# A change to a kernel

A Trainium2 kernel in raw Bass. Each change is traced through the code before it is run; then its result is given, and at the end why.

## The inputs

From the reference program:

~~~python
kernel_name = 'mk_adj_ffn_d1_adj_r2_1af256'
~~~

The reference program's inputs, by name, type and shape:

~~~text
x: float32 [8192, 128]
adj: float32 [8192, 8192]
L0_gnn_gcn_w: float32 [128, 128]
L0_gnn_gcn_b: float32 [128]
L0_gnn_ln_g: float32 [128]
L0_gnn_ln_b: float32 [128]
L0_gnn_w_in: float32 [128, 512]
L0_gnn_conv_w: float32 [256, 4]
L0_gnn_conv_b: float32 [256]
L0_gnn_w_xp: float32 [256, 40]
L0_gnn_w_dt: float32 [8, 256]
L0_gnn_b_dt: float32 [256]
L0_gnn_A_log: float32 [256, 16]
L0_gnn_D_skip: float32 [256]
L0_gnn_w_out: float32 [256, 128]
L0_ffn_W1: float32 [128, 512]
L0_ffn_b1: float32 [512]
L0_ffn_Wg: float32 [512, 8]
L0_ffn_bg: float32 [8]
L0_ffn_Wd: float32 [8, 512, 128]
L0_ffn_bd: float32 [8, 128]
~~~

## The kernel

This version passes the check below. Parts that the changes do not touch are left out, as marked.

~~~python
from contextlib import ExitStack
import concourse.bass as bass
from concourse import mybir
P = 128
T = 512
SLOTS = 16
GROUP = 2
RING = 4
BC_RING = 4
EPS = 1e-5
TAPS = 4
EXPERTS = 8
PICKS = 4
FLUSH = 5
REC = 2 * P + 2
OUT_SLOTS = (0, 10, 11, 12)
EVEN = (2,) * SLOTS
# ... lines 18 to 23 left out
LEAD = {0: (4, 3, 3, 3, 3, 3), 1: (4, 3, 2), 2: (3, 3), 3: (4,)}
FRONT = {0: (6, 6, 7, 7, 8, 8, 9, 10, 11, 12, 12, 13, 14, 15, 15, 15),
# ... lines 26 to 36 left out
COLS = {}
# ... lines 38 to 43 left out
def gnn_mamba_moe(nc, x_rows, x_cols, adj, vecs, consts, sel, gcn_w, w_in, w_xp, w_dt, w_out, W1, Wg, Wd, bd, out):
    J = x_rows.shape[1]
    N = x_cols.shape[1]
    TILES = N // T
    GROUPS = J // GROUP
    BLOCKS = T // P
    BATCHES = TILES - 4
    SPACE = EXPERTS * 2048
    AREAS, PARTS = 4, 8
    assert TILES % 2 == 0 and TILES >= 6 and GROUPS % RING == 0 and GROUP * GROUPS == J
    with ExitStack() as ctx:
        def sb(name, shape, dt=F32):
            return ctx.enter_context(nc.sbuf_tensor(name, shape, dt))
        def bank(name, n=1):
# ... lines 58 to 68 left out
        negA = sb("negA", [P, 2, SLOTS])
# ... lines 70 to 78 left out
        soft = sb("soft", [P, 2, T])
        dt_sb = sb("dt_sb", [P, 2, 2, T])
        dtu_sb = sb("dtu_sb", [P, 2, T])
        low_sb = sb("low_sb", [40, T])
        rows_sb = sb("rows_sb", [2 * SLOTS, T])
        bc_ring = sb("bc_ring", [P, BC_RING, 2, T])
        bc_dram = nc.dram_tensor("bc_dram", (2, SLOTS, 2, T), F32)
# ... lines 86 to 88 left out
        state = sb("state", [P, 2, SLOTS])
        y_sum = sb("y_sum", [P, 2, T])
        y_gated = soft
        x_tile = sb("x_tile", [P, BLOCKS, P])
        xn_cols = soft[:, 0]
# ... lines 94 to 97 left out
        shift = sb("shift", [P, BLOCKS])
        logit = sb("logit", [P, BLOCKS, EXPERTS])
        pick = sb("pick", [P, BLOCKS, EXPERTS])
# ... lines 101 to 107 stand in the diff
        xn_rows, x1_rows = rec[:, :, :, 0:P], rec[:, :, :, P:2 * P]
# ... lines 109 to 115 stand in the diff
        place = sb("place", [P, BLOCKS, EXPERTS])
        dest = sb("dest", [P, BLOCKS], U32)
        dest_f = sb("dest_f", [P, BLOCKS])
# ... lines 119 to 123 left out
        cand = sb("cand", [P, EXPERTS, PICKS])
        left = sb("left", [P, EXPERTS, PICKS])
        chosen = sb("chosen", [P, PICKS, EXPERTS * PICKS])
# ... lines 127 to 132 stand in the diff
        got = sb("got", [P, 2, PICKS, REC])
        wd_ring = sb("wd_ring", [P, 2, PICKS, 4 * P + P // 2])
        bt_sb = sb("bt_sb", [P, T])
# ... lines 136 to 138 left out
        def carve(first, n):
            return late_[:, first:first + n]
        got_late = carve(0, 2 * PICKS * REC).rearrange("p (n j c) -> p n j c", n=2, j=PICKS)
# ... lines 142 to 150 left out
        ps_adj = bank("ps_adj")
        inject = bank("inject", 2)
        ps_f = bank("ps_f", 2)
        ps_y = bank("ps_y")
        ps_e = bank("ps_e", 2)
        x_flat = x_rows.rearrange("p j c -> (p j) c")
        def vec(name, j=0, n=1):
            first = COLS[name][0] + j
            return vec_sb[:, first:first + n]
# ... lines 160 to 163 left out
        def lane_of(f):
            return ((front_a, H3, ps_f), (bt_sb, H2, ps_e))[f % 2]
        def rows_of(f):
            return (got[:, 0], got[:, 1], got_late[:, 0], got_late[:, 1], got[:, 0])[f]
        def experts_of(f):
            return (wd_ring[:, 0], wd_ring[:, 1], wd_late, wd_ring[:, 0], wd_ring[:, 1])[f]
        def dense_bank(n):
            return (ps_adj[:, 0], inject[:, 0], inject[:, 1], ps_y[:, 0])[n]
        def over_halves(ap):
            return ap.unsqueeze(1).broadcast_to([P, 2, T])
        def over_experts(ap):
            return ap.unsqueeze(2).broadcast_to([P, BLOCKS, EXPERTS])
        def over_picks(ap):
            return ap.unsqueeze(2).broadcast_to([P, EXPERTS, PICKS])
        def over_turns(ap):
            return ap.rearrange("p e m -> p (e m)").unsqueeze(1).broadcast_to([P, PICKS, EXPERTS * PICKS])
        def cells(ap):
            return ap.rearrange("p b c -> p (b c)")
        def over_blocks(ap):
            return ap.unsqueeze(1).broadcast_to([P, BLOCKS, EXPERTS])
        PER = {}
        def sem(name, per=1):
            s = ctx.enter_context(nc.semaphore(name))
            PER[name] = per
            return s
        weights_in = sem("weights_in")
        node_in = [sem(f"node_in{n}") for n in range(8)]
# ... lines 191 to 197 stand in the diff
            sem("node_sum"), sem("node_cen"), sem("node_sq"), sem("node_var"), sem("node_ready"))
        node_ln, node_rstd = sem("node_ln"), sem("node_rstd")
        agg_ready, gcn_done, gcn_ready = sem("agg_ready"), sem("gcn_done"), sem("gcn_ready")
# ... lines 201 to 203 left out
        conv_first, conv_step = sem("conv_first", 2), sem("conv_step", 2 * (TAPS - 1))
        u_ready, dbc_done = sem("u_ready"), sem("dbc_done")
        rows_ready, low_ready, rows_out = sem("rows_ready"), sem("low_ready"), sem("rows_out", 16)
# ... lines 207 to 213 stand in the diff
        y_ready, wout_done, x_in, x1_ready = sem("y_ready"), sem("wout_done"), sem("x_in", 16), sem("x1_ready")
        stat_step = sem("stat_step", 2 * BLOCKS + 1)
        ln2_ready, rstd2_ready, xn_ready = sem("ln2_ready"), sem("rstd2_ready"), sem("xn_ready", BLOCKS)
        id_step = sem("id_step")
        xt_done, xt_ready = sem("xt_done"), sem("xt_ready")
# ... lines 219 to 225 stand in the diff
        o_ready = sem("o_ready", PICKS + 1)
        row_late, wd_late_in = [sem(f"row_late{f}") for f in range(FLUSH)], [sem(f"wd_late{f}") for f in range(FLUSH)]
        dense_in, coef_ready, coef_t_done, coef_t_ready = (
            sem("dense_in"), sem("coef_ready"), sem("coef_t_done"), sem("coef_t_ready"))
        base_done, unit_done, sum_step, last_out = sem("base_done"), sem("unit_done"), sem("sum_step"), sem("last_out")
        class Count:
            def __init__(self, eng, i):
                self.eng, self.i = eng, i
            def value(self, s, d, n):
                v = (self.i + d) * PER[s.name] + n
                return v if v > 0 else None
            def landed(self, pair, d, r):
                self.wait(pair[r], d, 16 * PICKS - 8 * PICKS * r)
            def wait(self, s, d, n):
                v = self.value(s, d, n)
                if v is not None:
                    self.eng.wait_ge(s, v)
        def stages(i):
            live = lambda k: 0 <= k < TILES
            return dict(adjacency=live(i + 2), front=live(i + 1), mamba=live(i), ffn=live(i - 1), scatter=live(i - 2),
                        batch=0 <= i - 4 < BATCHES, late=0 <= i - 5 < BATCHES)
        def bodies(eng, body):
            for i in range(-2, TILES):
                body(i, i % 2, **stages(i))
        def groups_at(i, s):
            found, tile = [], i + 1
            for table in (LEAD, MAIN):
                counts = table.get(i, () if table is LEAD else SHARE)
                if 0 <= tile < TILES and counts:
                    first = GROUPS - sum(counts) if table is LEAD else 0
                    at = first + sum(counts[:s])
# ... lines 257 to 259 left out
        def next_state(s, mamba, front):
            if s + 1 < SLOTS:
# ... lines 262 to 265 left out
        def _(sp):
            def small_weights():
                sp.wait_ge(pad_ready, 1)
                for dst, src in ((vec_sb[:], vecs), (const_sb[:], consts), (gcn_sb[:], gcn_w), (win_sb[:], w_in),
                                 (wxp_sb[:], w_xp), (wdt_sb[:], w_dt[0:40]), (wout_sb[:], w_out), (w1_sb[:], W1), (wg_sb[:, :, 0:EXPERTS], Wg),
                                 (H[0:EXPERTS, 0, 0:P], bd[0:EXPERTS, 0])):
                    sp.dma_start(dst, src).then_inc(weights_in, 16)
# ... lines 273 to 283 stand in the diff
                width = size * REC // P // PARTS
# ... lines 285 to 290 stand in the diff
                    sp.dma_start(dst[:, j], wd_rows.ap()[bass.ds(e, 1)].rearrange("a p n -> p (a n)")
                                 ).then_inc(done, 16)
            def body(i, p, adjacency, front, mamba, ffn, scatter, batch, late):
                c = Count(sp, i)
                q = 1 - p
                if i == TILES - 2:
                    sp.wait_ge(adj_used, GROUPS * TILES)
                    sp.dma_start(wd_dense, Wd).then_inc(dense_in, 16)
                    sp.dma_start(bd_cells, bd[0:BLOCKS * EXPERTS].rearrange("p b c -> p (b c)")).then_inc(dense_in, 16)
                for s in range(SLOTS):
                    for tile, g in groups_at(i, s):
                        dma = sp.dma_start(ring[:, g % RING], adj[tile, g])
# ... lines 303 to 308 left out
                    if i in (1, 2, 3):
                        k = SLOTS * (i - 1) + s
                        for n in range(AREAS * PARTS * k // (3 * SLOTS), AREAS * PARTS * (k + 1) // (3 * SLOTS)):
# ... lines 312 to 314 left out
                    if s == 0 and i == 4:
                        sp.wait_ge(table_in, 16 * 2 * EXPERTS)
# ... lines 317 to 340 stand in the diff
                sp.wait_ge(out_in[r], 16 * PICKS * ((BATCHES + FLUSH + 1 - r) // 2))
            sp.wait_ge(last_out, 16)
        @block.gpsimd
        def _(pool):
            def constant(dst, pattern, base, lanes):
# ... lines 346 to 352 stand in the diff
            constant(head[:], [[1, EXPERTS]], 0, 0)
# ... lines 354 to 365 stand in the diff
                    in_=rec[:, q, b], in_offset=None).then_inc(scat_in, 16)
            def scatter_out(r, j):
                nc.gpsimd.indirect_dma_start(
                    out=out, out_offset=bass.IndirectOffsetOnAxis(ap=out_at[:, r, j:j + 1], axis=0),
                    in_=o_sb[:, r, j], in_offset=None, bounds_check=N - 1, oob_is_err=False).then_inc(out_in[r], 16)
            def body(i, p, adjacency, front, mamba, ffn, scatter, batch, late):
# ... lines 372 to 377 stand in the diff
                    if scatter and s == 1:
                        if i - 2 < AREAS:
                            pool.wait_ge(zero_in[i - 2], 16 * PARTS)
# ... lines 381 to 400 stand in the diff
                            c.wait(inject_ready, d, t + 1)
                        c.wait(y_step, 0, s - 1)
# ... lines 403 to 408 stand in the diff
                        b = s - 1
                        scatter_rows(p, b)
# ... lines 411 to 439 stand in the diff
            part = J // 8
            for e in range(8):
                rows = slice(e * part, (e + 1) * part)
                act.dma_start(nodes[:, rows], x_rows[:, rows]).then_inc(node_in[e], 16)
# ... lines 444 to 468 left out
            def body(i, p, adjacency, front, mamba, ffn, scatter, batch, late):
                c = Count(act, i)
                q = 1 - p
                fast = ffn and not front
                f = FRONT.get(i, range(SLOTS))
                def keep_state(s):
                    for d, t, live in ((0, s - 1, mamba), (-1, SLOTS - 1, ffn)):
                        if live and (t >= 0 if d == 0 else s == 0):
                            c.wait(scan_ready, d, t + 1)
# ... lines 478 to 484 stand in the diff
                                                       scale=negA[:, h, t:t + 1])
                        exp.then_inc(decay_ready, 1)
                def fetch_rows(s):
                    for d, t in ((0, s + 2), (1, s + 2 - SLOTS)):
                        if (mamba if d == 0 else front) and 0 <= t < SLOTS:
                            if t == 0:
                                c.wait(rows_out, d, 16)
                            c.wait(hc_ready, d, t - BC_RING + 1)
                            act.dma_start(bc_ring[:, t % BC_RING],
                                          bc_dram.ap()[p if d == 0 else q, t:t + 1].broadcast_to([P, 2, T])
                                          ).then_inc(bc_in[t % BC_RING], 16)
                for s in range(SLOTS):
# ... lines 497 to 514 left out
                    if ffn and s == (2 if fast else 4):
# ... lines 516 to 520 left out
                    if ffn and s == (3 if fast else 5):
# ... lines 522 to 525 left out
                    if ffn and s == (4 if fast else 6):
# ... lines 527 to 550 left out
                    if s in (8, 11, 13) or fast and s == 5:
# ... lines 552 to 557 left out
                    if ffn and s == (5 if fast else 8):
# ... lines 559 to 562 left out
                    if front and s == f[8] or ffn and s == (5 if fast else 8):
# ... lines 564 to 572 left out
                    if batch and s == 10:
# ... lines 574 to 576 left out
                    if front and s == f[11]:
# ... lines 578 to 580 left out
                        for h in range(2):
                            c.wait(dt_done, 1, h + 1)
                            nc.scalar.activation(soft[:, h], ps_f[:, 1 - h], ACT.Abs, bias=vec("b_dt", h)
                                                 ).then_inc(abs_ready, 1)
                            nc.scalar.activation(dt_sb[:, q, h], ps_f[:, 1 - h], ACT.Relu, bias=vec("b_dt", h)
                                                 ).then_inc(relu_ready, 1)
                    if front and s == f[12]:
                        for h in range(2):
                            c.wait(abs_ready, 1, h + 1)
                            nc.scalar.activation(soft[:, h], soft[:, h], ACT.Exp, scale=-1.0).then_inc(exp_ready, 1)
                        for h in range(2):
                            c.wait(exp_ready, 1, h + 1)
                            nc.scalar.activation(soft[:, h], soft[:, h], ACT.Ln, bias=1.0).then_inc(soft_ready, 1)
                    if ffn and s == (7 if fast else 13):
                        c.wait(gate_step, -1, 4)
                        nc.scalar.activation(expo[:], logit[:], ACT.Exp).then_inc(expo_ready, 1)
                    if batch and s in (11, 13):
                        if s == 11:
                            c.wait(by_done, -5, PICKS)
# ... lines 600 to 604 left out
                    if not (s in (8, 11, 13) or fast and s == 5):
                        exp_decay(s)
                    fetch_rows(s)
                    if ffn and s == (6 if fast else 10):
                        logit_columns(c, front)
            bodies(act, body)
            def columns(f):
                c = Count(act, BATCHES + f)
                cols, _, bank = lane_of(f)
                c.wait(bt_done, 0, 1)
                c.wait(bh_done, -2, 4)
                nc.scalar.copy(cols[:], bank[:, 0]).then_inc(bt_ready, 1)
            def gelu(f, ks):
                c = Count(act, BATCHES + f)
                _, hid, bank = lane_of(f)
                c.wait(by_done, -2, PICKS)
                for k in ks:
                    c.wait(bh_done, 0, k + 1)
                    nc.scalar.activation(hid[:, k], bank[:, 1 - k % 2], ACT.Gelu, bias=vec("b1", k)
                                         ).then_inc(bh_ready, 1)
            c = Count(act, TILES)
# ... lines 626 to 652 left out
            for f in (3, 4):
                columns(f)
                gelu(f, (0, 1))
# ... lines 656 to 669 stand in the diff
            def rows(ap, e):
                return ap[:, e * part:(e + 1) * part].unsqueeze(2).broadcast_to([P, part, P])
            for e in range(10):
                if e < 8:
# ... lines 674 to 677 left out
                    nc.vector.scalar_tensor_tensor(out=block_, in0=rows(row_sum, e), scalar=-1.0 / P, in1=block_,
                                                   op0=ALU.mult, op1=ALU.add).then_inc(node_cen, 1)
# ... lines 680 to 683 left out
                if e >= 2:
                    block_ = nodes[:, (e - 2) * part:(e - 1) * part]
                    dve.wait_ge(node_rstd, e - 1)
                    nc.vector.tensor_tensor(block_, block_, rows(row_rstd, e - 2), ALU.mult).then_inc(node_ready, 1)
# ... lines 688 to 693 left out
            nc.vector.tensor_scalar_mul(rest, rest, 1.0 / EXPERTS).then_inc(part_step, 1)
            for n in range(3):
                dve.wait_ge(part_step, 2 * n + 1)
                nc.vector.tensor_copy(bd_parts[:, n], rest).then_inc(part_step, 1)
# ... lines 698 to 710 stand in the diff
                after(1)
                nc.vector.scalar_tensor_tensor(out=has[:], in0=cand[:], scalar=float(EXPERTS * (1 if flush else P)),
                                               in1=over_picks(tail[:]), op0=ALU.add, op1=ALU.is_le
                                               ).then_inc(mark, 1)
                after(2)
                nc.vector.tensor_tensor_scan(cells(order[:]), unit_row[:], cells(has[:]), 0.0, ALU.mult, ALU.add
                                             ).then_inc(mark, 1)
                after(3)
                nc.vector.tensor_tensor(order[:], order[:], has[:], ALU.mult).then_inc(mark, 1)
                after(4)
                nc.vector.tensor_tensor(chosen[:], over_turns(order[:]), turn[:], ALU.is_equal).then_inc(mark, 1)
                nc.vector.scalar_tensor_tensor(out=left[:], in0=order[:], scalar=float(PICKS), in1=has[:],
                                               op0=ALU.is_le, op1=ALU.mult).then_inc(mark, 1)
                after(5)
                nc.vector.tensor_tensor(weigh[:], chosen[:], over_turns(cand[:]), ALU.mult).then_inc(mark, 1)
                after(6)
                nc.vector.reduce_sum(taken[:], left[:], AX).then_inc(mark, 1)
                after(7)
                nc.vector.reduce_sum(first_f[:, 0], weigh[:], AX).then_inc(mark, 1)
                after(8)
# ... lines 731 to 737 stand in the diff
                nc.vector.tensor_scalar(row_at[:, r], row_at[:, r], SPACE - 1, None, ALU.bitwise_and
                                        ).then_inc(mark, 1)
                if flush:
# ... lines 741 to 760 stand in the diff
                                                   scalar=rows[:, j, 2 * P:2 * P + 1], in1=rows[:, j, P:2 * P],
                                                   op0=ALU.mult, op1=ALU.add).then_inc(o_ready, 1)
            def destinations(c, d):
                c.wait(rank_done, d, 1)
                c.wait(scat_in, d - 1, 16 * BLOCKS)
                counts = ps_y[:, 0, 0:BLOCKS * EXPERTS].rearrange("p (b e) -> p b e", b=BLOCKS)
                nc.vector.tensor_tensor(place[:], counts, over_blocks(tail[:]), ALU.add).then_inc(dest_step, 1)
                c.wait(dest_step, d, 1)
                nc.vector.tensor_tensor(place[:], place[:], pick_bf[:], ALU.mult).then_inc(dest_step, 1)
# ... lines 770 to 774 left out
                nc.vector.tensor_scalar(dest[:], dest[:], SPACE - 1, None, ALU.bitwise_and
                                        ).then_inc(dest_step, 1)
                nc.vector.tensor_tensor(tail[:], ps_y[:, 0, BLOCKS * EXPERTS:(BLOCKS + 1) * EXPERTS], tail[:],
                                        ALU.add).then_inc(dest_step, 1)
            def residual(c, q):
                c.wait(wout_done, -1, 1)
                c.wait(x_in, -1, 16)
                c.wait(scat_in, -3, 16 * BLOCKS)
                nc.vector.tensor_tensor(x1_rows[:, q], ps_y[:, 0].rearrange("p (b c) -> p b c", b=BLOCKS),
                                        x_tile[:], ALU.add).then_inc(x1_ready, 1)
# ... lines 785 to 788 left out
                nc.vector.tensor_scalar_add(id_col[:, q], id_col[:, q], float(2 * T)).then_inc(id_step, 1)
                for b in range(BLOCKS):
                    nc.vector.bn_aggr(moments[:, b], stats[:, b]).then_inc(stat_step, 1)
            def norm_shift(c):
                c.wait(rstd2_ready, -1, 1)
                c.wait(xn_ready, -2, BLOCKS)
                nc.vector.scalar_tensor_tensor(out=shift[:], in0=moments[:, :, 0], scalar=-1.0, in1=rstd2[:],
                                               op0=ALU.mult, op1=ALU.mult).then_inc(stat_step, 1)
            def gated(c, q):
                t = SLOTS - 1
                c.wait(hc_ready, -1, t + 1)
                c.wait(y_step, -1, t)
                nc.vector.tensor_tensor(y_sum[:], y_sum[:], h_c[:, t % 2], ALU.add).then_inc(y_step, 1)
                c.wait(y_step, -1, SLOTS)
                nc.vector.tensor_tensor(y_gated[:], y_sum[:], z_sb[:, q], ALU.mult).then_inc(y_ready, 1)
            def logits_below_max(c):
# ... lines 805 to 809 left out
                nc.vector.tensor_tensor(logit[:], logit[:], over_blocks(vec("bg", 0, EXPERTS)), ALU.add
# ... lines 811 to 816 left out
            def probability(c, q):
                c.wait(gate_step, -1, 4)
                nc.vector.scalar_tensor_tensor(out=pick[:], in0=logit[:], scalar=0.0,
                                               in1=over_blocks(vec("desc", 0, EXPERTS)), op0=ALU.is_ge,
                                               op1=ALU.mult).then_inc(gate_step, 1)
# ... lines 822 to 831 left out
            def body(i, p, adjacency, front, mamba, ffn, scatter, batch, late):
                c = Count(dve, i)
                q = 1 - p
                fast = ffn and not front
                f = FRONT.get(i, range(SLOTS))
                for s in range(SLOTS):
                    if mamba:
# ... lines 839 to 842 left out
                        for h in range(2):
                            scan = nc.vector.tensor_tensor_scan(hidden[:, s % 2, h], decay[:, s % 2, h],
                                                                inject[:, h], state[:, h, s:s + 1],
                                                                ALU.mult, ALU.add)
# ... lines 847 to 849 left out
                    if fast and s == 9:
                        destinations(c, -1)
                        c.wait(ctrl_step, -4, 13)
                        control(c, 0, 2, True)
                    if batch and s == 1:
                        c.wait(dest_step, -2, 6)
                        c.wait(ctrl_step, -5, 13)
                        c.landed(row_in, -6, p)
                        c.landed(wd_in, -6, p)
                        control(c, -4, p, False)
                    if ffn and s == (1 if fast else 3):
                        residual(c, q)
                    if ffn and s == (3 if fast else 4):
                        norm_shift(c)
# ... lines 864 to 873 stand in the diff
                        c.wait(hc_ready, 0, 1)
                        c.wait(u_ready, 0, 1)
                        c.wait(y_ready, 0, 0)
                        for h in range(2):
                            step = nc.vector.scalar_tensor_tensor(
                                out=y_sum[:, h], in0=u_sb[:, h], scalar=vec("D", h), in1=h_c[:, 0, h],
                                op0=ALU.mult, op1=ALU.add)
                        step.then_inc(y_step, 1)
                    if mamba and s > 1:
                        c.wait(hc_ready, 0, s)
                        c.wait(y_step, 0, s - 1)
                        nc.vector.tensor_tensor(y_sum[:], y_sum[:], h_c[:, (s - 1) % 2], ALU.add).then_inc(y_step, 1)
                    if front and s == f[7]:
                        for k in range(1, TAPS):
                            for h in range(2):
# ... lines 889 to 892 left out
                                nc.vector.scalar_tensor_tensor(
                                    out=u_sb[:, h], in0=conv_in[:, h, k:k + T], scalar=vec("conv_w", TAPS * h + k),
                                    in1=u_sb[:, h], op0=ALU.mult, op1=ALU.add).then_inc(conv_step, 1)
                    if ffn and s == (7 if fast else 12):
                        logits_below_max(c)
                    if ffn and s == (8 if fast else 14):
                        probability(c, q)
                    if batch and s == 15:
                        c.landed(row_in, -4, p)
# ... lines 902 to 908 stand in the diff
                    for d, t in next_state(s, mamba, front):
                        c.wait(dtu_ready, d, 1)
                        c.wait(bc_in[t % BC_RING], d, 16 * (t // BC_RING + 1))
                        c.wait(scan_ready, d, t)
                        nc.vector.tensor_tensor(inject[:], dtu_sb[:], over_halves(bc_ring[:, t % BC_RING, 0]),
# ... lines 914 to 924 stand in the diff
                for n in range(4):
                    e = 4 * half + n
                    at = 1 + 9 * b + e
# ... lines 928 to 931 left out
                    else:
                        acc = odd_sum if e % 2 else sums[:, b]
                        step = nc.vector.scalar_tensor_tensor(out=acc, in0=src, scalar=w, in1=acc,
                                                              op0=ALU.mult, op1=ALU.add)
                    step.then_inc(sum_step, 1)
                if half:
                    dve.wait_ge(sum_step, 1 + 9 * b + 8)
                    nc.vector.tensor_tensor(sums[:, b], sums[:, b], odd_sum, ALU.add).then_inc(sum_step, 1)
            c = Count(dve, TILES)
# ... lines 941 to 951 left out
            nc.vector.tensor_tensor(coef[:], pick_bf[:], over_experts(prob_col[:, 1]), ALU.mult).then_inc(coef_ready, 1)
            finish_late(1)
            dve.wait_ge(base_done, 1)
            nc.vector.tensor_tensor(sums, ps_y[:, 0].rearrange("p (b c) -> p b c", b=BLOCKS), x1_rows[:, 1], ALU.add
# ... lines 956 to 968 left out
        def _(pe):
            def product(dst, pairs):
                for n, (stationary, moving) in enumerate(pairs):
                    last = nc.tensor.matmul(dst, stationary, moving, start=(n == 0), stop=(n == len(pairs) - 1))
# ... lines 973 to 978 left out
            def transpose(rows, bank):
                for j in range(PICKS):
                    last = nc.tensor.transpose(bank[:, j * P:(j + 1) * P], rows[:, j, 0:P], ident)
                last.then_inc(bt_done, 1)
            def experts(hid, weights, bank):
# ... lines 984 to 990 stand in the diff
                nc.tensor.matmul(ps_y[:, 0, 0:n], tri[:], flat, start=True, stop=False)
                for b in range(1, BLOCKS):
                    nc.tensor.matmul(ps_y[:, 0, b * EXPERTS:n], ones[:], flat[:, 0:n - b * EXPERTS],
                                     start=False, stop=(b == BLOCKS - 1))
                product(ps_y[:, 0, n:n + EXPERTS], [(ones[:], pick_bf[:, b]) for b in range(BLOCKS)]
# ... lines 996 to 1016 left out
            def body(i, p, adjacency, front, mamba, ffn, scatter, batch, late):
                c = Count(pe, i)
                q = 1 - p
                fast = ffn and not front
                f = FRONT.get(i, range(SLOTS))
                for s in range(SLOTS):
# ... lines 1023 to 1031 left out
                            last = nc.tensor.matmul(ps_adj[:, 0], nodes[:, m], ring[:, g % RING, m % GROUP],
                                                    start=(m == 0), stop=(m == J - 1))
                        last.then_inc(adj_used, 1)
# ... lines 1035 to 1041 stand in the diff
                    if front and s == f[1]:
                        c.wait(gcn_ready, 1, 1)
                        product(ps_f[:, 0], [(center, front_b[:])]).then_inc(cen_done, 1)
# ... lines 1045 to 1062 left out
                    if ffn and s == 7:
                        c.wait(xt_ready, -1, 1)
                        c.wait(bh_ready, -5, 4)
                        c.wait(o_ready, -5, PICKS + 1)
# ... lines 1067 to 1082 left out
                    if fast and s == 9:
                        c.wait(gate_step, -1, 9)
                        rank()
                    if batch and s == 9:
                        c.landed(row_in, -4, p)
                        c.wait(h_ready, -1, 4)
                        transpose(got[:, p], ps_e[:, 0])
                    if ffn and s == (8 if fast else 11):
                        if fast:
# ... lines 1092 to 1094 left out
                    if ffn and s == 10 and not fast:
                        logit_parts_of(c)
                    if batch and s in (10, 12):
                        if s == 10:
                            c.wait(bt_ready, -4, 1)
                            c.wait(o_ready, -5, PICKS + 1)
# ... lines 1101 to 1104 left out
                    if batch and s == 14:
# ... lines 1106 to 1108 left out
                    if ffn and not fast and s == 15:
# ... lines 1110 to 1112 left out
            def columns(f):
                c = Count(pe, BATCHES + f)
                pe.wait_ge(row_late[f], 16 * PICKS)
                c.wait(bh_ready, -2, 4)
                c.wait(o_ready, -2, PICKS + 1)
                transpose(rows_of(f), lane_of(f)[2][:, 0])
            def hidden_units(f, ks):
                c = Count(pe, BATCHES + f)
                cols, _, bank = lane_of(f)
                c.wait(bt_ready, 0, 1)
                for k in ks:
                    if k > 1:
                        c.wait(bh_ready, 0, k - 1)
                    product(bank[:, 1 - k % 2], [(w1_sb[:, k], cols[:])]).then_inc(bh_done, 1)
            def expert(f):
                Count(pe, BATCHES + f).wait(bh_ready, 0, 4)
                pe.wait_ge(wd_late_in[f], 16 * PICKS)
                experts(lane_of(f)[1], experts_of(f), lane_of(f)[2][:, 1])
# ... lines 1131 to 1138 left out
            c = Count(pe, TILES)
# ... lines 1140 to 1183 left out
def kernel(**inputs):
# ... lines 1185 to 1190 left out
    N, D = x.shape
# ... lines 1192 to 1195 left out
    for name, v in (("gcn_b", a["gnn_gcn_b"][:, None]), ("ln_g", a["gnn_ln_g"][:, None]),
# ... lines 1197 to 1200 left out
                    ("bg", np.broadcast_to(a["ffn_bg"], (P, EXPERTS))),
                    ("desc", np.broadcast_to(np.arange(EXPERTS, 0, -1, dtype=np.float32), (P, EXPERTS)))):
        first, n = COLS[name]
        vecs[:, first:first + n] = v
    eye = np.eye(P, dtype=np.float32)
    mean = np.full((P, P), 1.0 / P, np.float32)
    consts = np.stack([eye, eye - mean, mean], axis=1)
# ... lines 1208 to 1212 left out
    for first in (0, 32, 64):
        w_xp[:, :, first:first + 8] = xp[:, :, 0:8]
        w_dt[first:first + 8] = a["gnn_w_dt"].reshape(8, 2, P)
    bd = np.zeros((3, T // P, EXPERTS, T // P, P), np.float32)
    for b in range(T // P):
        bd[:, b, :, b] = a["ffn_bd"]
    bd = bd.reshape(-1, T // P, P)
    arrays = {
# ... lines 1221 to 1226 left out
        "Wd": a["ffn_Wd"].reshape(EXPERTS, 4, P, P).transpose(2, 1, 0, 3), "bd": bd,
# ... lines 1228 to 1230 left out
    args = [nc.dram_tensor(k, v.shape, mybir.dt.from_np(v.dtype), kind="ExternalInput").ap()
            for k, v in arrays.items()]
    out = nc.dram_tensor("out", (N, D), F32, kind="ExternalOutput").ap()
# ... lines 1234 to 1236 left out
~~~

## The check

Each version is built for the chip and then run in the instruction-level simulator with its race detector on. The run must end, and the outputs must be finite and agree with the reference within bounds. A version can fail by a data race, a semaphore race, a deadlock, NaN or inf, wrong values, a read of memory that it has not written, or a refusal by the build. The simulator fills memory that was never written with NaN and refuses most reads of bytes that still belong to an earlier tile.

## Change 1, to the kernel above

~~~diff
--- before.py
+++ after.py
@@ -101,7 +101,7 @@
         pick_bf = sb("pick_bf", [P, BLOCKS, EXPERTS], BF16)
         expo = sb("expo", [P, BLOCKS, EXPERTS])
         top = sb("top", [P, 3, BLOCKS])
-        bins = nc.dram_tensor("bins", (SPACE + 1, REC), F32)
+        bins = nc.dram_tensor("bins", (SPACE, REC), F32)
         wd_rows = nc.dram_tensor("wd_rows", (EXPERTS, P, 4 * P + P // 2), F32)
         bd_parts = sb("bd_parts", [EXPERTS, 3, P], BF16)
         rec = sb("rec", [P, 2, BLOCKS, REC])
@@ -109,7 +109,6 @@
         prob_col, id_col = rec[:, :, :, 2 * P], rec[:, :, :, 2 * P + 1]
         tri, ones = sb("tri", [P, P], BF16), sb("ones", [P, P], BF16)
         lane = sb("lane", [P, 1])
-        lane8 = sb("lane8", [P, 1])
         need = sb("need", [P, 1])
         tail = sb("tail", [P, EXPERTS])
         head = sb("head", [P, EXPERTS])
@@ -127,6 +126,7 @@
         weigh = sb("weigh", [P, PICKS, EXPERTS * PICKS])
         taken = sb("taken", [P, EXPERTS])
         first_f = sb("first_f", [P, 2, PICKS])
+        absent = sb("absent", [P, FLUSH, PICKS])
         row_at = sb("row_at", [P, 2 + FLUSH, PICKS], U32)
         owner = sb("owner", [P, 2 + FLUSH, PICKS], U32)
         out_at = sb("out_at", [P, 2, PICKS], U32)
@@ -191,7 +191,7 @@
         ring_in = [sem(f"ring_in{r}") for r in range(RING)]
         adj_used = sem("adj_used", GROUPS)
         pad_ready, part_logits, cols_ready = sem("pad_ready"), sem("part_logits"), sem("cols_ready")
-        table_in, last_in, part_step, part_in = sem("table_in"), sem("last_in"), sem("part_step"), sem("part_in")
+        table_in, part_step, part_in = sem("table_in"), sem("part_step"), sem("part_in")
         zero_in = [sem(f"zero_in{n}") for n in range(AREAS)]
         start_v, start_a, start_p, start_c = sem("start_v"), sem("start_a"), sem("start_p"), sem("start_c")
         node_sum, node_cen, node_sq, node_var, node_ready = (
@@ -207,7 +207,7 @@
         bc_in = [sem(f"bc_in{k}", 16 * SLOTS // BC_RING) for k in range(BC_RING)]
         dt_done, abs_ready, relu_ready, exp_ready, soft_ready, dt_ready, dtu_ready = (
             sem("dt_done", 2), sem("abs_ready", 2), sem("relu_ready", 2), sem("exp_ready", 2), sem("soft_ready", 2),
-            sem("dt_ready"), sem("dtu_ready"))
+            sem("dt_ready", 16), sem("dtu_ready"))
         decay_ready, inject_ready, scan_ready = (
             sem("decay_ready", SLOTS), sem("inject_ready", SLOTS), sem("scan_ready", SLOTS))
         hc_ready, state_ready, y_step = sem("hc_ready", SLOTS), sem("state_ready", SLOTS), sem("y_step", SLOTS)
@@ -219,7 +219,7 @@
         h_done, h_ready, logit_done = sem("h_done", 4), sem("h_ready", 4), sem("logit_done")
         gate_step, expo_ready, rank_done = sem("gate_step", 9), sem("expo_ready"), sem("rank_done")
         dest_step, scat_in = sem("dest_step", 6), sem("scat_in", 16 * BLOCKS)
-        ctrl_step, flush_step = sem("ctrl_step", 13), sem("flush_step", 20)
+        ctrl_step, flush_step = sem("ctrl_step", 13), sem("flush_step", 17)
         row_in, wd_in, out_in = ([sem(f"{n}{r}", 8 * PICKS) for r in range(2)] for n in ("row_in", "wd_in", "out_in"))
         bt_done, bt_ready = sem("bt_done"), sem("bt_ready")
         bh_done, bh_ready, by_done = sem("bh_done", 4), sem("bh_ready", 4), sem("by_done", PICKS)
@@ -273,11 +273,8 @@
             def expert_row(e):
                 sp.dma_start(wd_rows.ap()[e, :, 0:4 * P].rearrange("p (k c) -> p k c", k=4), Wd[:, :, e]
                              ).then_inc(table_in, 16)
-                sp.dma_start(wd_rows.ap()[e, :, 4 * P:], bd[e:e + 1, 0, 0:P // 2].broadcast_to([P, P // 2])
+                sp.dma_start(wd_rows.ap()[e, :, 4 * P:], bd[0:1, 1, 0:P // 2].broadcast_to([P, P // 2])
                              ).then_inc(table_in, 16)
-                if e == 0:
-                    sp.wait_ge(start_c, 10)
-                    sp.dma_start(bins.ap()[SPACE:], got[0:1, 0, 0]).then_inc(last_in, 16)
             def clear_bins(n):
                 area, part = n // PARTS, n % PARTS
                 size = SPACE // AREAS
@@ -285,6 +282,10 @@
                 cells_of = bins.ap()[area * size:(area + 1) * size].rearrange("(p n) c -> p (n c)", p=P)
                 sp.dma_start(cells_of[:, part * width:(part + 1) * width],
                              nodes[:].rearrange("p j d -> p (j d)")[:, 0:width]).then_inc(zero_in[area], 16)
+            def load_rows(dst, slot, done):
+                for j in range(PICKS):
+                    first = sp.value_load(row_at[0:1, slot, j:j + 1], min_val=0, max_val=SPACE - EXPERTS * (P - 1) - 1)
+                    sp.dma_start(dst[:, j], bins.ap()[bass.ds(first, P, EXPERTS)]).then_inc(done, 16)
             def load_experts(dst, slot, done):
                 for j in range(PICKS):
                     e = sp.value_load(owner[0:1, slot, j:j + 1], min_val=0, max_val=EXPERTS - 1)
@@ -317,24 +318,44 @@
                         sp.wait_ge(part_step, 6)
                         sp.dma_start(wd_rows.ap()[:, 0:3, 4 * P:],
                                      bd_parts[:].bitcast(F32)).then_inc(part_in, 16)
-                    if s == 7 and batch:
+                    if s == 9 and batch:
+                        for n in range(AREAS):
+                            sp.wait_ge(zero_in[n], 16 * PARTS)
+                        c.wait(ctrl_step, -4, 13)
+                        c.wait(scat_in, -2, 16 * BLOCKS)
+                        c.wait(o_ready, -6, PICKS + 1)
+                        load_rows(got[:, p], p, row_in[p])
+                    if s == 10 and batch:
                         sp.wait_ge(part_in, 16)
                         c.wait(by_done, -6, PICKS)
-                        c.wait(ctrl_step, -4, 13)
                         load_experts(wd_ring[:, p], p, wd_in[p])
+                    if s == 13 and i == TILES - 1:
+                        c.wait(scat_in, -1, 16 * BLOCKS)
+                        late_rows(0)
+                        late_experts(0, -2)
                     if s == SLOTS - 1 and mamba:
                         used = c.value(x1_ready, 0, 0)
                         dma = sp.dma_start(x_tile[:], x_flat[i * T:(i + 1) * T, :].rearrange("(b p) c -> p b c", p=P))
                         if used is not None:
                             dma.wait_op(x1_ready, used, "sem-ge")
                         dma.then_inc(x_in, 16)
+            def late_rows(f):
+                sp.wait_ge(flush_step, 17 * f + 17)
+                load_rows(rows_of(f), 2 + f, row_late[f])
+            def late_experts(f, d):
+                if d is not None:
+                    Count(sp, BATCHES + f).wait(by_done, d, PICKS)
+                load_experts(experts_of(f), 2 + f, wd_late_in[f])
             bodies(sp, body)
-            for f in range(FLUSH):
-                k = BATCHES + f
-                if f != 2:
-                    Count(sp, k).wait(by_done, -2 if f < 2 else -3, PICKS)
-                sp.wait_ge(flush_step, 20 * f + 20)
-                load_experts(experts_of(f), 2 + f, wd_late_in[f])
+            late_rows(1)
+            late_rows(2)
+            late_experts(1, -2)
+            late_experts(2, None)
+            late_rows(3)
+            late_experts(3, -3)
+            sp.wait_ge(o_ready, (BATCHES + 1) * (PICKS + 1))
+            late_rows(4)
+            late_experts(4, -3)
             sp.wait_ge(sum_step, 1 + 9 * BLOCKS)
             sp.dma_start(out[(TILES - 1) * T:, :].rearrange("(b p) c -> p b c", p=P), sums).then_inc(last_out, 16)
             for r in range(2):
@@ -346,7 +367,6 @@
                 nc.gpsimd.iota(dst, pattern, base=base, channel_multiplier=lanes,
                                allow_small_or_imprecise_dtypes=True).then_inc(start_c, 1)
             constant(lane[:], [[0, 1]], 0, 1)
-            constant(lane8[:], [[0, 1]], 0, EXPERTS)
             constant(need[:], [[0, 1]], EXPERTS, EXPERTS)
             constant(offset[:], [[0, EXPERTS], [EXPERTS * P, PICKS]], 0, 0)
             constant(turn[:], [[1, PICKS], [0, EXPERTS * PICKS]], 1, 0)
@@ -354,12 +374,6 @@
             constant(bt_sb[:, 0:P], [[1, P]], 0, 0)
             for q in range(2):
                 constant(id_col[:, q], [[P, BLOCKS]], q * T - 2 * T, 1)
-            pool.wait_ge(start_v, 1)
-            constant(got[0:1, 0, 0, REC - 1:REC], [[0, 1]], 1 << 30, 0)
-            def gather_rows(dst, slot, j, done):
-                nc.gpsimd.indirect_dma_start(
-                    out=dst[:, j], out_offset=None, in_=bins.ap(),
-                    in_offset=bass.IndirectOffsetOnAxis(ap=row_at[:, slot, j:j + 1], axis=0)).then_inc(done, 16)
             def scatter_rows(q, b):
                 nc.gpsimd.indirect_dma_start(
                     out=bins.ap(), out_offset=bass.IndirectOffsetOnAxis(ap=dest[:, b:b + 1], axis=0),
@@ -372,6 +386,7 @@
                 c = Count(pool, i)
                 q = 1 - p
                 fast = ffn and not front
+                f = FRONT.get(i, range(SLOTS))
                 for s in range(SLOTS):
                     if late and s in OUT_SLOTS:
                         c.wait(o_ready, -5, PICKS + 1)
@@ -381,20 +396,10 @@
                         c.wait(dest_step, -2, 6)
                         c.wait(xn_ready, -2, BLOCKS)
                         c.wait(id_step, -2, 1)
-                    if batch and s == 6:
-                        pool.wait_ge(last_in, 16)
-                        for n in range(AREAS):
-                            pool.wait_ge(zero_in[n], 16 * PARTS)
-                        c.wait(ctrl_step, -4, 13)
-                        c.wait(scat_in, -2, 16 * BLOCKS)
-                        c.wait(o_ready, -6, PICKS + 1)
                     if fast and s == 10:
                         c.wait(dest_step, -1, 6)
                         c.wait(xn_ready, -1, BLOCKS)
                         c.wait(id_step, -1, 1)
-                    if fast and s == 13:
-                        c.wait(scat_in, -1, 16 * BLOCKS)
-                        pool.wait_ge(flush_step, 20)
                     if mamba:
                         c.wait(scan_ready, 0, s + 1)
                         for d, t in next_state(s, mamba, front):
@@ -403,6 +408,10 @@
                         nc.gpsimd.tensor_tensor(h_c[:, s % 2], hidden[:, s % 2],
                                                 over_halves(bc_ring[:, s % BC_RING, 1]), ALU.mult
                                                 ).then_inc(hc_ready, 1)
+                    if front and s == f[13]:
+                        c.wait(soft_ready, 1, 2)
+                        c.wait(relu_ready, 1, 2)
+                        nc.gpsimd.dma_start(dt_sb[:, q], soft[:], accum_op=ALU.add).then_inc(dt_ready, 16)
                     if late and s in OUT_SLOTS:
                         scatter_out(q, OUT_SLOTS.index(s))
                     if scatter and s in (1, 2, 3, 4):
@@ -411,29 +420,13 @@
                     if fast and s in (10, 11):
                         for b in (2 * s - 20, 2 * s - 19):
                             scatter_rows(q, b)
-                    if fast and s in (13, 14):
-                        for j in (2 * s - 26, 2 * s - 25):
-                            gather_rows(rows_of(0), 2, j, row_late[0])
-                    if batch and s in (6, 7):
-                        for j in (2 * (s - 6), 2 * (s - 6) + 1):
-                            gather_rows(got[:, p], p, j, row_in[p])
             bodies(pool, body)
             def store_rows(f):
                 k = BATCHES + f
                 Count(pool, k).wait(o_ready, 0, PICKS + 1)
                 for j in range(PICKS):
                     scatter_out(k % 2, j)
-            def fetch_rows(f):
-                pool.wait_ge(flush_step, 20 * f + 20)
-                for j in range(PICKS):
-                    gather_rows(rows_of(f), 2 + f, j, row_late[f])
-            store_rows(-1)
-            fetch_rows(1)
-            fetch_rows(2)
-            store_rows(0)
-            fetch_rows(3)
-            fetch_rows(4)
-            for f in range(1, FLUSH):
+            for f in range(-1, FLUSH):
                 store_rows(f)
         @block.scalar
         def _(act):
@@ -478,7 +471,7 @@
                             nc.scalar.copy(state[:, :, t:t + 1], hidden[:, t % 2, :, T - 1:T]).then_inc(state_ready, 1)
                 def exp_decay(s):
                     for d, t in next_state(s, mamba, front):
-                        c.wait(dt_ready, d, 1)
+                        c.wait(dt_ready, d, 16)
                         c.wait(scan_ready, d, t - 1)
                         for h in range(2):
                             exp = nc.scalar.activation(decay[:, t % 2, h], dt_sb[:, p if d == 0 else q, h], ACT.Exp,
@@ -656,14 +649,13 @@
                 gelu(f, (2, 3))
         @block.vector
         def _(dve):
-            nc.vector.memset(got[0:1, 0, 0], 0.0).then_inc(start_v, 1)
             nc.vector.memset(wg_sb[:], 0.0).then_inc(pad_ready, 1)
             nc.vector.memset(state[:], 0.0).then_inc(start_v, 1)
             nc.vector.memset(conv_in[:], 0.0).then_inc(start_v, 1)
             nc.vector.memset(eps_col[:], EPS).then_inc(start_v, 1)
             nc.vector.memset(unit_row[:], 1.0).then_inc(start_v, 1)
             nc.vector.memset(ones[:], float(EXPERTS)).then_inc(start_v, 1)
-            dve.wait_ge(start_c, 9)
+            dve.wait_ge(start_c, 8)
             nc.vector.tensor_scalar(tri[:], bt_sb[:, 0:P], lane[:, 0:1], float(EXPERTS), ALU.is_gt, ALU.mult).then_inc(start_v, 1)
             nc.vector.tensor_copy(tail[:], head[:]).then_inc(start_v, 1)
             part = J // 8
@@ -698,13 +690,13 @@
                 if n < 2:
                     dve.wait_ge(part_step, 2 * n + 2)
                     nc.vector.tensor_tensor(rest, rest, bd_parts[:, n], ALU.subtract).then_inc(part_step, 1)
-            dve.wait_ge(start_v, 10)
+            dve.wait_ge(start_v, 9)
             dve.wait_ge(part_step, 6)
             def control(c, d, r, flush):
                 mark = flush_step if flush else ctrl_step
                 def after(n):
                     if flush:
-                        dve.wait_ge(flush_step, 20 * d + n)
+                        dve.wait_ge(flush_step, 17 * d + n)
                     else:
                         c.wait(ctrl_step, d, n)
                 nc.vector.tensor_tensor(cand[:], over_picks(head[:]), offset[:], ALU.add).then_inc(mark, 1)
@@ -731,7 +723,7 @@
                 nc.vector.scalar_tensor_tensor(out=head[:], in0=taken[:], scalar=float(EXPERTS * P), in1=head[:],
                                                op0=ALU.mult, op1=ALU.add).then_inc(mark, 1)
                 after(9)
-                nc.vector.tensor_scalar(row_at[:, r], first_f[:, 0], lane8[:, 0:1], None, ALU.add).then_inc(mark, 1)
+                nc.vector.tensor_copy(row_at[:, r], first_f[:, 0]).then_inc(mark, 1)
                 after(11)
                 nc.vector.tensor_scalar(owner[:, r], row_at[:, r], EXPERTS - 1, None, ALU.bitwise_and
                                         ).then_inc(mark, 1)
@@ -741,20 +733,18 @@
                     nc.vector.tensor_tensor(left[:], over_picks(tail[:]), cand[:], ALU.subtract).then_inc(mark, 1)
                     after(14)
                     nc.vector.tensor_tensor(weigh[:], chosen[:], over_turns(left[:]), ALU.mult).then_inc(mark, 1)
-                    after(13)
-                    nc.vector.tensor_scalar_add(first_f[:, 0], row_at[:, r], -float(SPACE)).then_inc(mark, 1)
                     after(15)
                     nc.vector.reduce_sum(first_f[:, 1], weigh[:], AX).then_inc(mark, 1)
-                    after(17)
-                    nc.vector.tensor_scalar(first_f[:, 1], first_f[:, 1], need[:, 0:1], None, ALU.is_ge
-                                            ).then_inc(mark, 1)
-                    after(18)
-                    nc.vector.tensor_tensor(first_f[:, 0], first_f[:, 0], first_f[:, 1], ALU.mult).then_inc(mark, 1)
-                    after(19)
-                    nc.vector.tensor_scalar_add(row_at[:, r], first_f[:, 0], float(SPACE)).then_inc(mark, 1)
-            def finish(c, d, r, rows, bank):
+                    after(16)
+                    nc.vector.tensor_scalar(absent[:, r - 2], first_f[:, 1], need[:, 0:1], float(1 << 30), ALU.is_lt,
+                                            ALU.mult).then_inc(mark, 1)
+            def finish(c, d, r, rows, bank, f=None):
                 c.landed(out_in, d - 2, r)
-                nc.vector.tensor_copy(out_at[:, r], rows[:, :, REC - 1]).then_inc(o_ready, 1)
+                if f is None:
+                    nc.vector.tensor_copy(out_at[:, r], rows[:, :, REC - 1]).then_inc(o_ready, 1)
+                else:
+                    nc.vector.tensor_tensor(out_at[:, r], rows[:, :, REC - 1], absent[:, f], ALU.max
+                                            ).then_inc(o_ready, 1)
                 c.wait(by_done, d, PICKS)
                 for j in range(PICKS):
                     nc.vector.scalar_tensor_tensor(out=o_sb[:, r, j], in0=bank[:, j * P:(j + 1) * P],
@@ -864,10 +854,6 @@
                     if front and s == f[4]:
                         c.wait(rstd_ready, 1, 1)
                         nc.vector.tensor_tensor(front_a[:], ps_f[:, 0], front_b[:], ALU.mult).then_inc(hn_ready, 1)
-                    if front and s == f[13]:
-                        c.wait(soft_ready, 1, 2)
-                        c.wait(relu_ready, 1, 2)
-                        nc.vector.tensor_tensor(dt_sb[:, q], dt_sb[:, q], soft[:], ALU.add).then_inc(dt_ready, 1)
                     if ffn and s == 0:
                         gated(c, q)
                     if mamba and s == 1:
@@ -902,7 +888,7 @@
                         finish(c, -4, p, got[:, p], ps_e[:, 1])
                     if front and s == f[15]:
                         c.wait(inject_ready, 0, SLOTS)
-                        c.wait(dt_ready, 1, 1)
+                        c.wait(dt_ready, 1, 16)
                         c.wait(u_ready, 1, 1)
                         nc.vector.tensor_tensor(dtu_sb[:], dt_sb[:, q], u_sb[:], ALU.mult
                                                 ).then_inc(dtu_ready, 1)
@@ -914,11 +900,11 @@
                                                 ALU.mult).then_inc(inject_ready, 1)
             bodies(dve, body)
             def choose(f):
-                dve.wait_ge(flush_step, 20 * f)
+                dve.wait_ge(flush_step, 17 * f)
                 control(None, f, 2 + f, True)
             def finish_late(f):
                 dve.wait_ge(row_late[f], 16 * PICKS)
-                finish(Count(dve, BATCHES + f), 0, (BATCHES + f) % 2, rows_of(f), lane_of(f)[2][:, 1])
+                finish(Count(dve, BATCHES + f), 0, (BATCHES + f) % 2, rows_of(f), lane_of(f)[2][:, 1], f)
             def combine(u):
                 b, half = u // 2, u % 2
                 dve.wait_ge(unit_done, u + 1)
@@ -984,7 +970,7 @@
                 for j in range(PICKS):
                     product(bank[:, j * P:(j + 1) * P],
                             [(hid[:, k, j * P:(j + 1) * P], weights[:, j, k * P:(k + 1) * P]) for k in range(4)]
-                            + [(ones[0:3], weights[0:3, j, 4 * P:].bitcast(BF16))]).then_inc(by_done, 1)
+                            + [(ones[:], weights[:, j, 4 * P:].bitcast(BF16))]).then_inc(by_done, 1)
             def rank():
                 flat = cells(pick_bf[:])
                 n = BLOCKS * EXPERTS
@@ -1035,7 +1021,7 @@
                     if front and s == f[0]:
                         if i == -1:
                             pe.wait_ge(start_a, 2)
-                            pe.wait_ge(start_v, 10)
+                            pe.wait_ge(start_v, 9)
                         c.wait(agg_ready, 1, 1)
                         c.wait(dt_ready, 1, 0)
                         product(ps_f[:, 0], [(gcn_sb[:], front_a[:])]).then_inc(gcn_done, 1)
~~~

### Trace

1. Hunks in order.
- `bins` goes from SPACE+1 to SPACE rows. `lane8` is removed, and `absent` [P, 5, 4] fp32 (80 bytes a partition) is added.
- `last_in` is removed. `dt_ready` counts 16 per tile and `flush_step` 17.
- `expert_row` fills the bias columns from `bd[0:1, 1, 0:64]`. The store of the sentinel row goes.
- `load_rows` on SP is new: a register start and 128 rows of `bins` in steps of 8. It is called at s == 9, with experts at s == 10, and `late_rows`/`late_experts` serve the flush.
- Pool loses `lane8`, the sentinel constant, all gathers and their waits. It gains a DMA `dt_sb[:, q] += soft` at `s == f[13]`.
- ACT and DVE wait 16 on `dt_ready`. DVE loses the `got` memset and the dt add; `start_c` goes 9 to 8 and `start_v` 10 to 9.
- `control` keeps one row number per pick and builds `absent`. `finish` takes the max with it.
- PE multiplies the bias over 128 partitions rather than 3.

2. Start counts. Pool's constants are lane, need, offset, turn, head, bt_sb and two id_col, so 8, which meets `dve.wait_ge(start_c, 8)`. One `start_v` increment is gone, so 10 becomes 9 in the DVE and PE waits printed. Any use of `start_v` in ACT's omitted preamble is not visible and is not judged.

3. Do the flush steps add up to 17? cand 1, has 2, scan 3, order 4, chosen 5, left 6, weigh 7, taken 8, first_f 9, head 10, row_at 11, owner 12, and-mask 13, left 14, weigh 15, first_f[:,1] 16, absent 17. The reduce waits `after(15)` for weigh, and the last op waits `after(16)`. The count closes at 17, and `17 * f + 17` in SP agrees.

4. Is the strided row load in range? `head` starts at e and moves by 8*128 = 1024. Masked by 16383, the largest start is 7 + 15*1024 = 15367, which equals `max_val` = 16384 - 1016 - 1. The last row is 15367 + 1016 = 16383, inside SPACE rows, and no block wraps half-way. Each lane reads first + 8p, as the `lane8` sum did.

5. Does dropping the sentinel let bad records out? `absent` is 2^30 where first_f[:,1] < need = 8 + 8p, the complement of the old `is_ge`. An unchosen pick has 0 < 8, so every lane is absent. The max then puts `out_at` above N - 1 and `scatter_out` skips it with `oob_is_err=False`. Rows never scattered hold zeros by `clear_bins`, whose `zero_in` waits ahead of the row reads moved to SP.

6. Is the 128-partition bias product finite and right? Row 0 of `bd` is copy 0, block 0, expert 0, and it is filled only at second index 0. `bd[0:1, 1, 0:64]` is therefore zeros, so partitions 3 to 127 add nothing. `part_in` waits for the table writes and overwrites partitions 0 to 2. This closes.

7. The accumulate DMA, data side. The Trainium skill's DMA page says that accumulate during a DMA needs the GpSimd queue, and this one is issued there. `c.wait(soft_ready, 1, 2)` and `c.wait(relu_ready, 1, 2)` put both producers before it. DVE waits `c.wait(dt_ready, 1, 16)` before `dtu_sb`, and so before the next `gated` write to `soft`. ACT waits for the full 16 in `exp_decay`. The full count means that the data has landed, by the same page.

8. The accumulate DMA, order on Pool. The add moved from DVE to Pool, so what stands in front of it there? The body runs
`c.wait(scan_ready, 0, s + 1)`, then `for d, t in next_state(s, mamba, front):` with `c.wait(inject_ready, d, t + 1)`, then the `h_c` product, and only then `if front and s == f[13]:` with the DMA.
At i = 0 the table `FRONT[0]` is (6, 6, 7, 7, 8, 8, 9, 10, 11, 12, 12, 13, 14, 15, 15, 15), so f[13] = 15 and f[15] = 15. Both `mamba` and `front` are live.

9. What does `next_state(15, True, True)` give? Part of its body is left out. The printed DVE code settles it: tile 1's first inject comes from DVE's `next_state` loop, and it needs `dtu_ready` for d = 1, which is raised at s == f[15] = 15. It must therefore be issued in that s = 15 pass with (d, t) = (1, 0); otherwise the passing kernel would never inject it. Pool calls the same function with the same arguments.

10. Values at i = 0, s = 15. Pool waits for `inject_ready` >= (0 + 1)*16 + 0 + 1 = 17. Tile 0 gives 16 of these: t = 0 at i = -1 and t = 1 to 15 at s = 0 to 14. The 17th is tile 1's t = 0 on DVE, after `c.wait(dtu_ready, 1, 1)`, value 2.
The second `dtu_ready` comes from DVE's product behind `c.wait(dt_ready, 1, 16)`, value (0 + 1)*16 + 16 = 32. The first 16 came from Pool's DMA at i = -1, where `mamba` is false and the inject wait is absent. The other 16 come only from Pool's DMA at i = 0, which stands after Pool's wait for 17.

11. Can anything break the cycle? No other instruction increments `dt_ready`, since the DVE add was removed. Formerly DVE did the add, dtu and inject itself without needing Pool's s = 15 work, so Pool's wait was met. Now Pool waits for inject 17, inject 17 for dtu 2, dtu 2 for dt 32, and dt 32 for Pool. Pool's program order cannot lift the DMA above its own wait, so the stop occurs on every schedule.

12. Remaining places. The s = 9 loads repeat the old guards (`zero_in`, `ctrl_step`, `scat_in`, `o_ready`), and `load_experts` at s = 10 follows SP's `ctrl_step` wait. These, and the late loads, come at i = 4 or later, after the stall.

13. Weighing. The row arithmetic, absent mask, bias zeros and counts close. The certain fault is the circular wait at tile 0's last slot, before any batch or output work. The remaining doubt is a builder check on the register-strided slice, which could stop the kernel earlier. The forecast is a hang among Pool, DVE and the accumulate DMA.

Verdict before the run: it deadlocks (chance of passing: 4 in 100).

### Result

The version deadlocked.

~~~text
DeadlockException: Deadlock detected!
simulate(): machine quiescent with 5 timeline(s) still parked — deadlock:
  Core 0: PL waits for DVE, DVE waits for PL.
  Core 0: PL is stuck at I-2742 (EventSemaphore, just before kernel.py:408): inject_ready (Sem166) is 16 and must be >= 17. DVE I-8158 (TensorTensor, kernel.py:899) would add 1, but comes 3 instructions after I-8153, where DVE is stuck; 239 more instructions would add to it.
  Core 0: DVE is stuck at I-8153 (EventSemaphore, just before kernel.py:893): dt_ready (Sem163) is 16 and must be >= 32. PL I-2746 (DMACopy, kernel.py:414) would add 16, but comes 3 instructions after I-2742, where PL is stuck; 14 more instructions would add to it.
  Core 0: SP is stuck at I-167 (DMACopy, kernel.py:303): adj_used (Sem113) is 96 and must be >= 97. PE I-13431 (Matmult, kernel.py:1018) would add 1, but comes 13 instructions after I-13415, where PE is stuck; 415 more instructions would add to it.
  Core 0: ACT is stuck at I-4527 (EventSemaphore, just before kernel.py:477): dt_ready (Sem163) is 16 and must be >= 32. PL I-2746 (DMACopy, kernel.py:414) would add 16, but comes 3 instructions after I-2742, where PL is stuck; 14 more instructions would add to it.
  Core 0: PE is stuck at I-13415 (EventSemaphore, just before kernel.py:958): agg_ready (Sem135) is 2 and must be >= 3. ACT I-4552 (TensorCopy, kernel.py:494) would add 1, but comes 16 instructions after I-4527, where ACT is stuck; 13 more instructions would add to it.
~~~

## Trying a fix

Steps 8 to 11 found this: PL's `inject_ready` 16 of 17 and DVE's and ACT's `dt_ready` 16 of 32 are that circle. Pool must issue the `dt_sb` accumulate before its inject wait; moving the block above `if mamba:` keeps the add on the DMA queue.

~~~diff
--- before.py
+++ after.py
@@ -401,4 +401,8 @@
                         c.wait(xn_ready, -1, BLOCKS)
                         c.wait(id_step, -1, 1)
+                    if front and s == f[13]:
+                        c.wait(soft_ready, 1, 2)
+                        c.wait(relu_ready, 1, 2)
+                        nc.gpsimd.dma_start(dt_sb[:, q], soft[:], accum_op=ALU.add).then_inc(dt_ready, 16)
                     if mamba:
                         c.wait(scan_ready, 0, s + 1)
@@ -409,8 +413,4 @@
                                                 over_halves(bc_ring[:, s % BC_RING, 1]), ALU.mult
                                                 ).then_inc(hc_ready, 1)
-                    if front and s == f[13]:
-                        c.wait(soft_ready, 1, 2)
-                        c.wait(relu_ready, 1, 2)
-                        nc.gpsimd.dma_start(dt_sb[:, q], soft[:], accum_op=ALU.add).then_inc(dt_ready, 16)
                     if late and s in OUT_SLOTS:
                         scatter_out(q, OUT_SLOTS.index(s))
~~~

At tile 0, `soft_ready` comes from ACT at s = 14, which by the printed lines needs no `h_c` product of slot 15. The DMA then raises `dt_ready` to 32, DVE raises `dtu_ready` and inject 17, and Pool goes on. Counts and space stay as they are. The main risk is the flush, which the stall hid: the order of `choose` and `finish_late` on DVE is partly left out. A pass is more likely than not. Chance of passing: 72 in 100.

The patched version passed the check.

The pass confirms the forecast, and the order of `choose` and `finish_late`, partly left out, holds in the simulator; the patched version was not run on a chip. The try argues only the pass at i = 0; for the other passes, which rest partly on left-out lines such as the rest of `FRONT`, the run alone shows that no circle forms. The patch cures the cycle but puts the slot's `h_c` product behind `soft_ready` and `relu_ready`. "DVE's and ACT's ... are that circle" is false for ACT: PL and DVE form it, and ACT waits downstream.

## Why change 1 failed

A wait holds back everything later on its queue, by the code and confirmed by the message. In the earlier kernel DVE did the add itself, ahead of its own product and inject, so Pool's wait could be met. A chip would hang too: the Trainium skill's page on debugging hangs lists unsatisfiable semaphore waits as a cause.

The trace in hindsight. The trace's verdict was right, and steps 8 to 11 decided it.

Step 5 is false in "Rows never scattered hold zeros": `clear_bins` copies from `nodes`, which at i = 1 to 3 holds the normalised node rows that PE still multiplies. Those cells hold node values, so the `absent` mask, not zeros, is what keeps them out of the output. The slip does not touch the deadlock.

Step 9 inferred the left-out body of `next_state`; the message bears it out. Step 2 left ACT's use of `start_v` open; the patched version settles that for the simulator, as it does the builder doubt in step 13 about the register-strided slice.

To carry over. When an operation moves to another queue, or to another place in its own, list the waits that stand before its new place on that queue, and check that none needs a count that only follows from the moved operation's own increment.
